# A change to a kernel

A Trainium2 kernel in raw Bass. Each change is traced through the code before it is run; then its result is given, and at the end why.

## The inputs

From the reference program:

~~~python
kernel_name = 'mk_conv_preact_d1_conv_nchw128_r4_0f927a'
~~~

The reference program's inputs, by name, type and shape:

~~~text
x: float32 [2, 32, 64, 64]
L0_conv_e0b0c1: float32 [32, 32, 3, 3]
L0_conv_e0b0c2: float32 [32, 32, 3, 3]
L0_conv_e0b1c1: float32 [32, 32, 3, 3]
L0_conv_e0b1c2: float32 [32, 32, 3, 3]
L0_conv_e1b0c1: float32 [32, 32, 3, 3]
L0_conv_e1b0c2: float32 [32, 32, 3, 3]
L0_conv_e1b0ds: float32 [32, 32, 1, 1]
L0_conv_e1b1c1: float32 [32, 32, 3, 3]
L0_conv_e1b1c2: float32 [32, 32, 3, 3]
L0_conv_e2b0c1: float32 [32, 32, 3, 3]
L0_conv_e2b0c2: float32 [32, 32, 3, 3]
L0_conv_e2b0ds: float32 [32, 32, 1, 1]
L0_conv_e2b1c1: float32 [32, 32, 3, 3]
L0_conv_e2b1c2: float32 [32, 32, 3, 3]
L0_conv_dec0w: float32 [32, 32, 2, 2]
L0_conv_dec1w: float32 [32, 32, 2, 2]
~~~

## The kernel

This version passes the check below. Parts that the changes do not touch are left out, as marked.

~~~python
from contextlib import ExitStack
from concourse import mybir
F32 = mybir.dt.float32
F32R = mybir.dt.float32r
BF16 = mybir.dt.bfloat16
ACT = mybir.ActivationFunctionType
ALU = mybir.AluOpType
IMAGES, CH, SIDE = 2, 32, 64
P = 4 * CH
BLOCKS = [SIDE // 2, SIDE // 4, SIDE // 8]
FRONT = [2, 2, 1]
EVEN_ROWS = [f + b + 1 for f, b in zip(FRONT, BLOCKS)]
EVEN_COLS = [38, 22, 12]
ODD_ROWS = [b + 1 for b in BLOCKS]
ODD_COLS = [BLOCKS[0] + 1, BLOCKS[1] + 1, BLOCKS[2] + 2]
FLAT_PITCH = BLOCKS[0] + 1
FLAT = (BLOCKS[0] + 2) * FLAT_PITCH + 2
ODD0_PITCH = 36
PITCH_1 = BLOCKS[1] + 1
FLAT_1 = (BLOCKS[1] + 2) * PITCH_1 + 2
RUN_1 = ODD_ROWS[1] * PITCH_1 + 1
EARLY_RUN = 8 * PITCH_1
ODD1_PITCH = BLOCKS[1] + 2
BN_SCALE = float(1.0 / (1.0 + 0.001) ** 0.5)
GN_EPS = 1e-5
BANK = 512
BANKS = 8
STATS = 6
STATS_ROWS = [(0, 10), (10, 12), (22, 10)]
VALUES = STATS * len(STATS_ROWS)
NORM_ROWS = [(0, 12), (12, 20)]
LOW_ROWS = [(12, 11), (23, 9)]
WARM_UP = [22, 14]
FILL = 2
DEC0_BANKS = [4, 5, 6, 7]
BY_ACT = {3, 7}
RAW_SLOTS = 4
RELU_SLOTS = 4
WEIGHTS = [
    ("e0b0c1", 4, 1.0), ("e0b0c2", 4, BN_SCALE ** 2), ("e0b1c1", 4, BN_SCALE), ("e0b1c2", 4, BN_SCALE),
    ("e1b0c1", 7, BN_SCALE), ("e1b0c2", 4, BN_SCALE), ("e1b0ds", 1, BN_SCALE),
    ("e1b1c1", 4, BN_SCALE), ("e1b1c2", 4, BN_SCALE),
    ("e2b0c1", 7, BN_SCALE), ("e2b0c2", 4, BN_SCALE), ("e2b0ds", 1, BN_SCALE),
    ("e2b1c1", 4, BN_SCALE), ("e2b1c2", 4, BN_SCALE),
    ("dec0w", 4, BN_SCALE), ("dec1w", 4, BN_SCALE ** 3),
]
STAGE_NAMES = [w[0] for w in WEIGHTS if not w[0].endswith("ds")]
STAGE = {name: s for s, name in enumerate(STAGE_NAMES)}
W_INDEX = {name: k for k, (name, _, _) in enumerate(WEIGHTS)}
WHOLE = [(1, 1), (1, 2), (2, 1), (2, 2), (0, 0)]
SIDES = [(0, 0, 2 * CH, 2 * CH, (0, 1)), (0, 2 * CH, 2 * CH, 2 * CH, (0, 2)),
         (1, 0, CH, CH, (1, 0)), (1, CH, 3 * CH, CH, (1, 0)),
         (1, 2 * CH, CH, CH, (2, 0)), (1, 3 * CH, 3 * CH, CH, (2, 0))]
SIDES_BY_ACT = {(1, 0): 2, (1, 1): 2, (2, 0): 3, (2, 1): 2}
class Stage:
    def __init__(self, name, kind, level, rows, residual=None, shortcut=None):
        self.name, self.kind, self.level, self.rows = name, kind, level, rows
        self.residual, self.shortcut = residual, shortcut
        self.together = level == 2 or kind in ("dec0", "dec1")
        self.direct = level > 0
        self.from_bank = self.direct and kind == "even"
        if kind in ("dec0", "dec1"):
            self.total = 2 if kind == "dec0" else 8
            return
        self.total = ODD_ROWS[level] if kind in ("odd", "down") else BLOCKS[level]
STAGES = [
    Stage("e0b0c1", "odd", 0, 11),
    Stage("e0b0c2", "even", 0, 16, residual="normed"),
    Stage("e0b1c1", "odd", 0, 11),
    Stage("e0b1c2", "even", 0, 16, residual="block0"),
    Stage("e1b0c1", "down", 1, 17),
    Stage("e1b0c2", "even", 1, 16, shortcut="e1b0ds"),
    Stage("e1b1c1", "odd", 1, 17),
    Stage("e1b1c2", "even", 1, 16, shortcut="identity"),
    Stage("e2b0c1", "down", 2, 9),
    Stage("e2b0c2", "even", 2, 8, shortcut="e2b0ds"),
    Stage("e2b1c1", "odd", 2, 9),
    Stage("e2b1c2", "even", 2, 8, shortcut="identity"),
    Stage("dec0w", "dec0", 1, 1),
    Stage("dec1w", "dec1", 0, 1),
]
RELU_WIDTH = STAGES[0].rows * ODD_COLS[0] + 1
class Piece:
    def __init__(self, stage, index, images, row, rows):
        self.stage, self.index, self.images, self.row, self.rows = stage, index, images, row, rows
def cut_pieces():
    pieces = []
    for s, stage in enumerate(STAGES):
        for images in [range(IMAGES)] if stage.together else [range(i, i + 1) for i in range(IMAGES)]:
            for row in range(0, stage.total, stage.rows):
                pieces.append(Piece(s, len(pieces), images, row, min(stage.rows, stage.total - row)))
    return pieces
PIECES = cut_pieces()
def last_piece(stage, images, last_row):
    return max(p.index for p in PIECES if p.stage == stage and p.images[0] <= images[-1]
               and images[0] <= p.images[-1] and p.row <= last_row)
def last_row_read(piece):
    stage = STAGES[piece.stage]
    end = piece.row + piece.rows - 1
    if stage.kind == "odd":
        return min(end, BLOCKS[stage.level] - 1)
    if stage.kind == "down":
        return min(2 * end, BLOCKS[stage.level - 1] - 1)
    if stage.kind == "even":
        return end + 1
    return BLOCKS[2] - 1 if stage.kind == "dec0" else piece.row // 4
def build(nc, x, consts, weights, out):
    ctx = ExitStack()
    with ctx:
        def sb(name, shape, dt=F32):
            return ctx.enter_context(nc.sbuf_tensor(name, shape, dt))
        def sem(name):
            return ctx.enter_context(nc.semaphore(name))
        x_sb = sb("x_sb", [P, IMAGES, 32, 32])
        normed = sb("normed", [P, IMAGES, 32, 32])
        block0 = sb("block0", [P, IMAGES, 32, 32])
        skip0 = sb("skip0", [P, 8, IMAGES, 2, 8, 8])
        skip1 = sb("skip1", [P, 2, 2, 2, IMAGES, 8, 8], F32R)
        result = sb("result", [P, 8, IMAGES * 2 * 64])
        split0 = sb("split0", [P, 2, IMAGES, 2, 2, FLAT_1], F32R)
        even = [None] + [sb(f"even{v}", [P, 2, IMAGES, EVEN_ROWS[v], EVEN_COLS[v]], F32R) for v in (1, 2)]
        odd0 = sb("odd0", [P, 2, IMAGES, ODD_ROWS[0], ODD0_PITCH], F32R)
        flat1 = odd0[:].rearrange("p h i r c -> p (h i r c)")[:, 0:2 * IMAGES * FLAT_1].rearrange(
            "p (h i n) -> p h i n", h=2, i=IMAGES)
        odd2 = sb("odd2", [P, 2, IMAGES, ODD_ROWS[2], ODD_COLS[2]], F32R)
        corner2 = sb("corner2", [P, 2, IMAGES, BLOCKS[2], BLOCKS[2]], F32R)
        odd1_size, corner1_size = 2 * IMAGES * ODD_ROWS[1] * ODD1_PITCH, 2 * IMAGES * BLOCKS[1] ** 2
        shared = sb("shared", [P, 3 * odd1_size + corner1_size], F32R)
        flat0 = shared[:, 0:2 * IMAGES * FLAT].rearrange("p (h i n) -> p h i n", h=2, i=IMAGES)
        sides_1 = shared[:, 0:4 * IMAGES * RUN_1].rearrange("p (s h i n) -> p s h i n", s=2, h=2, i=IMAGES)
        odd1 = shared[:, 2 * odd1_size:3 * odd1_size].rearrange("p (h i r c) -> p h i r c", h=2, i=IMAGES,
                                                                r=ODD_ROWS[1])
        corner1 = shared[:, 3 * odd1_size:3 * odd1_size + corner1_size].rearrange(
            "p (h i r c) -> p h i r c", h=2, i=IMAGES, r=BLOCKS[1])
        odd = [odd0[:, :, :, :, 0:ODD_COLS[0]], odd1[:, :, :, :, 0:ODD_COLS[1]], odd2[:]]
        corner = [corner1, corner2[:]]
        sides_flat = shared[:, 0:8 * ODD_ROWS[2] * ODD_COLS[2]]
        sides = [None, sides_1, sides_flat.rearrange("p (s h i r c) -> p s h i r c", s=2, h=2, i=IMAGES,
                                                     r=ODD_ROWS[2])]
        up = shared[:, 3 * odd1_size:3 * odd1_size + corner1_size].rearrange("p (h q n) -> p h q n", h=2, q=2)
        inside = [sb(f"inside{v}", [P, IMAGES if v == 2 else 1, ODD_ROWS[v], ODD_COLS[v]]) for v in range(3)]
        zeros = sb("zeros", [P, BANK // 2], BF16)
        relu = sb("relu", [P, RELU_SLOTS, RELU_WIDTH])
        raw = sb("raw", [P, RAW_SLOTS, max(m for _, m, _ in WEIGHTS), P])
        w_sb = [sb(f"w_{n}", [P, 2, m, P], F32R) for n, m, _ in WEIGHTS]
        same_channel = sb("same_channel", [P, P])
        quad_mask = sb("quad_mask", [P, 4])[:]
        eye_r = sb("eye_r", [P, P], F32R)
        stats = sb("stats", [P, IMAGES, VALUES])
        moments = sb("moments", [P, IMAGES, 2])
        eps4 = sb("eps4", [P, 2])
        scratch = sb("scratch", [P, IMAGES, 8])
        psum = ctx.enter_context(nc.psum_tensor("psum", [P, BANKS, BANK], F32))
        const_loaded = sem("const_loaded")
        eye_loaded = sem("eye_loaded")
        x_loaded = [[sem(f"x_loaded{i}_{h}") for h in range(len(STATS_ROWS))] for i in range(IMAGES)]
        w_loaded = [sem(f"w_loaded_{n}") for n, _, _ in WEIGHTS]
        zeros_set = sem("zeros_set")
        eye_ready = sem("eye_ready")
        ground_set = sem("ground_set")
        norm_step = sem("norm_step")
        stats_spread = sem("stats_spread")
        stats_summed = sem("stats_summed")
        moments_ready = sem("moments_ready")
        deviation = sem("deviation")
        scale_ready = sem("scale_ready")
        norm_ready = sem("norm_ready")
        norm_hi_first = sem("norm_hi_first")
        norm_hi = sem("norm_hi")
        norm_lo_first = sem("norm_lo_first")
        norm_lo = sem("norm_lo")
        w_hi = sem("w_hi")
        w_lo_first = sem("w_lo_first")
        w_lo = sem("w_lo")
        summed = sem("summed")
        relu_ready = sem("relu_ready")
        hi_ready = sem("hi_ready")
        lo_ready = sem("lo_ready")
        lo_kept = sem("lo_kept")
        hi_direct = sem("hi_direct")
        lo_direct = sem("lo_direct")
        dec0_summed = sem("dec0_summed")
        up_hi = sem("up_hi")
        up_lo = sem("up_lo")
        last_summed = sem("last_summed")
        corner_by_dve = sem("corner_by_dve")
        sides_by_act = sem("sides_by_act")
        sides_by_dve = sem("sides_by_dve")
        corner_ready = sem("corner_ready")
        skip1_ready = sem("skip1_ready")
        skip0_scaled = sem("skip0_scaled")
        skip0_added = sem("skip0_added")
        skip0_ready = sem("skip0_ready")
        result_relu = sem("result_relu")
        result_added = sem("result_added")
        result_ready = sem("result_ready")
        stored = sem("stored")
        def wait_w_lo(engine, k):
            if k == 0:
                engine.wait_ge(w_lo_first, 1)
            else:
                engine.wait_ge(w_lo, k)
        def even_inside(level, half, images, row, rows):
            f, b = FRONT[level], BLOCKS[level]
            at = even[level][:, half, images[0]:images[-1] + 1, f + row:f + row + rows, f:f + b]
            return at if len(images) > 1 else at[:, 0]
        def flat_inside(half, images, row, rows):
            start = (row + 1) * FLAT_PITCH + 1
            lines = flat0[:, half, images[0], start:start + rows * FLAT_PITCH]
            return lines.rearrange("p (r c) -> p r c", c=FLAT_PITCH)[:, :, 0:BLOCKS[0]]
        def plane_inside(half, image, i, j, row=0, rows=BLOCKS[1], start=0, count=P):
            first = (row + 1) * PITCH_1 + 1
            lines = split0[start:start + count, half, image, i, j, first:first + rows * PITCH_1]
            return lines.rearrange("p (r c) -> p r c", c=PITCH_1)[:, :, 0:BLOCKS[1]]
        def planes_inside(half, image, i, row, rows):
            first = (row + 1) * PITCH_1 + 1
            lines = split0[:, half, image, i, :, first:first + rows * PITCH_1]
            return lines.rearrange("p j (r c) -> p j r c", c=PITCH_1)[:, :, :, 0:BLOCKS[1]]
        def flat1_inside(half, image):
            lines = flat1[:, half, image, PITCH_1 + 1:PITCH_1 + 1 + BLOCKS[1] * PITCH_1]
            return lines.rearrange("p (r c) -> p r c", c=PITCH_1)[:, :, 0:BLOCKS[1]]
        def made_by(piece, half):
            stage = STAGES[piece.stage]
            if stage.direct:
                return lo_direct if half else hi_direct
            if half == 0:
                return hi_ready
            return lo_ready if stage.residual is None else lo_kept
        def wait_half(engine, index, half):
            signal = made_by(PIECES[index], half)
            engine.wait_ge(signal, sum(made_by(p, half) is signal for p in PIECES[:index + 1]))
        def wait_relu(engine, index):
            if STAGES[PIECES[index].stage].from_bank:
                wait_half(engine, index, 1)
            else:
                engine.wait_ge(relu_ready, sum(not STAGES[p.stage].from_bank for p in PIECES[:index + 1]))
        def bank_of(piece):
            return psum[:, piece.index % BANKS, :]
        def blocks_in(flat, piece):
            stage = STAGES[piece.stage]
            cols = ODD_COLS[stage.level] if stage.kind in ("odd", "down") else BLOCKS[stage.level]
            count = len(piece.images)
            if count == 1:
                return flat[:, 0:piece.rows * cols].rearrange("p (r c) -> p r c", c=cols)
            return flat[:, 0:count * piece.rows * cols].rearrange("p (i r c) -> p i r c", i=count, c=cols)
        def fp32_of(piece):
            if STAGES[piece.stage].residual is not None:
                return block0[:, piece.images[0], piece.row:piece.row + piece.rows, :]
            return blocks_in(relu[:, piece.index % RELU_SLOTS, :], piece)
        def split_of(piece, half):
            stage = STAGES[piece.stage]
            if stage.kind in ("odd", "down"):
                at = odd[stage.level][:, half, piece.images[0]:piece.images[-1] + 1,
                                      piece.row:piece.row + piece.rows, :]
                return at if len(piece.images) > 1 else at[:, 0]
            if stage.name == "e0b0c2":
                return flat_inside(half, piece.images, piece.row, piece.rows)
            if stage.name == "e1b0c2":
                return flat1_inside(half, piece.images[0])
            return even_inside(stage.level, half, piece.images, piece.row, piece.rows)
        def dec0_sums(row):
            return psum[:, DEC0_BANKS[2 * row]:DEC0_BANKS[2 * row] + 2, 0:128]
        def up_half(half, row):
            return up[:, half, row].rearrange("p (j n) -> p j n", j=2)
        def last_bank(n):
            return psum[:, n, 0:256]
        def skip0_of(n):
            return skip0[:, n].rearrange("p i j a b -> p (i j a b)")
        def side_copy(level, image, copy, run=(0, RUN_1)):
            side, to, start, count, (sy, sx) = copy
            f = FRONT[level - 1] - 2
            if level == 1:
                first = sy // 2 * PITCH_1 + sx // 2
                source = split0[start:start + count, :, image, sy % 2, sx % 2, first + run[0]:first + run[1]]
                return sides[level][to:to + count, side, :, image, run[0]:run[1]], source.bitcast(F32)
            else:
                source = even[level - 1][start:start + count, :, image, f + sy:f + sy + 2 * ODD_ROWS[level] - 1:2,
                                         f + sx:f + sx + 2 * ODD_COLS[level] - 1:2]
            return sides[level][to:to + count, side, :, image], source.bitcast(F32)
        def corner_copy(level, image, q):
            f, b, i, j = FRONT[level - 1], BLOCKS[level - 1], q // 2, q % 2
            if level == 1:
                first = PITCH_1 + 1
                source = split0[0:CH, :, image, i, j, first:first + BLOCKS[1] * PITCH_1].rearrange(
                    "p h (r c) -> p h r c", c=PITCH_1)[:, :, :, 0:BLOCKS[1]]
            else:
                source = even[level - 1][0:CH, :, image, f + i:f + b:2, f + j:f + b:2]
            return corner[level - 1][CH * q:CH * q + CH, :, image], source.bitcast(F32)
        def source_of_level(level, image):
            return last_piece(STAGE["e0b1c2" if level == 1 else "e1b1c2"], [image], BLOCKS[level - 1] - 1)
        LEVEL0 = [p for p in PIECES if STAGES[p.stage].level == 0 and STAGES[p.stage].kind != "dec1"]
        LAST = [p for p in PIECES if STAGES[p.stage].kind == "dec1"]
        DEC0 = [p for p in PIECES if STAGES[p.stage].kind == "dec0"]
        spare = result[:].rearrange("p n c -> p (n c)")
        eye = spare[:, 4 * P:5 * P]
        spread = spare[:, 5 * P:5 * P + IMAGES * 4 * VALUES].rearrange("p (i q s) -> p i q s", i=IMAGES, q=4)
        block = ctx.enter_context(nc.Block())
        @block.sync
        def _(sp):
            def load_x(image):
                for n, (row, rows) in enumerate(STATS_ROWS):
                    sp.dma_start(x_sb[:, image, row:row + rows, :],
                                 x[:, image, row:row + rows, :]).then_inc(x_loaded[image][n], 16)
            load_x(0)
            sp.dma_start(same_channel[:], consts[:, 0:P]).then_inc(const_loaded, 16)
            for k, (name, products, _) in enumerate(WEIGHTS):
                if k >= RAW_SLOTS:
                    wait_w_lo(sp, k - RAW_SLOTS)
                sp.dma_start(raw[:, k % RAW_SLOTS, 0:products, :], weights[k][:]).then_inc(w_loaded[k], 16)
                if k == 0:
                    load_x(1)
                if k == 1:
                    sp.dma_start(eye, consts[:, P + 4:]).then_inc(eye_loaded, 16)
            stores = [(0, 1), (1, 1), (2, 2), (4, 2), (6, 2)]
            for first, count in stores:
                done = range(first + count)
                sp.wait_ge(result_ready, len([n for n in done if n not in BY_ACT]))
                if any(n in BY_ACT for n in done):
                    sp.wait_ge(result_added, len([n for n in done if n in BY_ACT]))
                sp.dma_start(out[:, first:first + count], result[:, first:first + count]).then_inc(stored, 16)
            sp.wait_ge(stored, 16 * len(stores))
        @block.gpsimd
        def _(pool):
            first = FLAT_PITCH + 1
            every = flat0.bitcast(F32).rearrange("p h i n -> p (h i) n")
            pool.memset(every[:, :, 0:first], 0.0)
            pool.memset(every[:, :, BLOCKS[0] * FLAT_PITCH + first - 1:], 0.0)
            pool.memset(every[:, :, first - 1 + FLAT_PITCH:BLOCKS[0] * FLAT_PITCH + 1:FLAT_PITCH],
                        0.0).then_inc(zeros_set, 1)
            def ground_1(lines):
                pool.memset(lines[:, :, 0:PITCH_1 + 1], 0.0)
                pool.memset(lines[:, :, (BLOCKS[1] + 1) * PITCH_1:], 0.0)
                pool.memset(lines[:, :, 2 * PITCH_1:(BLOCKS[1] + 1) * PITCH_1:PITCH_1], 0.0).then_inc(zeros_set, 1)
            ground_1(split0[:].bitcast(F32).rearrange("p h i a b n -> p (h i a b) n"))
            for v in (1, 2):
                f, b = FRONT[v], BLOCKS[v]
                maps = even[v][:].bitcast(F32).rearrange("p h i r c -> p (h i) r c")
                pool.memset(maps[:, :, 0:f, :], 0.0)
                pool.memset(maps[:, :, f + b:, :], 0.0)
                pool.memset(maps[:, :, f:f + b, 0:f], 0.0)
                pool.memset(maps[:, :, f:f + b, f + b:], 0.0).then_inc(zeros_set, 1)
            for image in range(IMAGES):
                pool.wait_ge(norm_ready, 2 * image + 2)
                pool.wait_ge(norm_hi, image + 1)
                for row, rows in LOW_ROWS:
                    pool.tensor_tensor(flat_inside(1, [image], row, rows), normed[:, image, row:row + rows, :],
                                       flat_inside(0, [image], row, rows).bitcast(F32),
                                       ALU.subtract).then_inc(norm_lo, 1)
            for piece in LEVEL0:
                if STAGES[piece.stage].residual is None:
                    wait_half(pool, piece.index, 0)
                    pool.tensor_tensor(split_of(piece, 1), fp32_of(piece), split_of(piece, 0).bitcast(F32),
                                       ALU.subtract).then_inc(lo_ready, 1)
            pool.wait_ge(summed, last_piece(STAGE["e0b1c2"], range(IMAGES), BLOCKS[0] - 1) + 1)
            ground_1(flat1.bitcast(F32).rearrange("p h i n -> p (h i) n"))
            wait_half(pool, last_piece(STAGE["e1b0c1"], range(IMAGES), 0), 1)
            for image in range(IMAGES):
                pool.wait_ge(skip0_scaled, image + 1)
                pool.tensor_tensor(normed[:, image], normed[:, image], x_sb[:, image], ALU.add).then_inc(skip0_added, 1)
            wait_half(pool, source_of_level(2, IMAGES - 1), 1)
            pool.wait_ge(corner_by_dve, 1)
            for i in range(2):
                for j in range(2):
                    first = FRONT[1]
                    source = even[1][:, :, :, first + i:first + BLOCKS[1]:2, first + j:first + BLOCKS[1]:2]
                    last = pool.tensor_copy(skip1[:, :, i, j], source.bitcast(F32))
                last.then_inc(skip1_ready, 1)
            for count, n in enumerate(sorted(BY_ACT)):
                pool.wait_ge(skip0_ready, IMAGES)
                pool.wait_ge(result_relu, count + 1)
                pool.tensor_tensor(result[:, n], result[:, n], skip0_of(n), ALU.add).then_inc(result_added, 1)
        @block.scalar
        def _(act):
            def weights_hi(k):
                _, products, scale = WEIGHTS[k]
                act.wait_ge(w_loaded[k], 16)
                act.activation(w_sb[k][:, 0], raw[:, k % RAW_SLOTS, 0:products, :], ACT.Copy,
                               scale=scale).then_inc(w_hi, 1)
            def gather_corners(level, image, quadrants=range(4)):
                for q in quadrants:
                    last = act.activation(*corner_copy(level, image, q), ACT.Copy)
                if quadrants[-1] == 3:
                    last.then_inc(corner_ready, 1)
            def gather_sides(level, image):
                wait_half(act, source_of_level(level, image), 1)
                for copy in SIDES[:SIDES_BY_ACT[level, image]]:
                    target, source = side_copy(level, image, copy)
                    last = act.activation(target, source, ACT.Copy)
                last.then_inc(sides_by_act, 1)
            act.wait_ge(ground_set, 1)
            act.activation(scratch[:, 0, 7:8], eps4[:, 0:1], ACT.Sqrt)
            for image in range(IMAGES):
                act.wait_ge(moments_ready, image + 1)
                act.activation(scratch[:, image, 0:1], moments[:, image, 1:2], ACT.Sqrt,
                               bias=eps4[:, 0:1], scale=4.0).then_inc(deviation, 1)
                if image == 0:
                    weights_hi(0)
                    act.wait_ge(zeros_set, 1)
                act.wait_ge(scale_ready, image + 1)
                row, rows = NORM_ROWS[1]
                act.activation(flat_inside(0, [image], row, rows), x_sb[:, image, row:row + rows, :],
                               ACT.Identity, bias=scratch[:, image, 6:7],
                               scale=scratch[:, image, 5:6]).then_inc(norm_hi, 1)
            act.wait_ge(eye_loaded, 16)
            act.activation(eye_r[:], eye, ACT.Copy).then_inc(eye_ready, 1)
            for piece in LEVEL0:
                wait_relu(act, piece.index)
                if STAGES[piece.stage].name == "e0b1c2":
                    for i in range(2):
                        last = act.activation(planes_inside(0, piece.images[0], i, piece.row // 2, piece.rows // 2),
                                              fp32_of(piece)[:, i::2].rearrange("p r (c b) -> p b r c", b=2), ACT.Relu)
                    last.then_inc(hi_ready, 1)
                else:
                    act.activation(split_of(piece, 0), fp32_of(piece), ACT.Relu).then_inc(hi_ready, 1)
                if piece.index + 1 < len(WEIGHTS):
                    weights_hi(piece.index + 1)
                if piece is LEVEL0[-3]:
                    gather_sides(1, 0)
                if piece is LEVEL0[-2]:
                    gather_corners(1, 0)
            def scale_skip0(image):
                act.activation(normed[:, image], block0[:, image], ACT.Relu, scale=BN_SCALE).then_inc(skip0_scaled, 1)
            wait_half(act, LEVEL0[-2].index, 1)
            for copy in SIDES[:SIDES_BY_ACT[1, 1]] + SIDES[-1:]:
                act.activation(*side_copy(1, 1, copy, (0, EARLY_RUN)), ACT.Copy)
            wait_half(act, LEVEL0[-1].index, 1)
            for copy in SIDES[:SIDES_BY_ACT[1, 1]]:
                last = act.activation(*side_copy(1, 1, copy, (EARLY_RUN, RUN_1)), ACT.Copy)
            last.then_inc(sides_by_act, 1)
            scale_skip0(0)
            gather_corners(1, 1)
            scale_skip0(1)
            gather_sides(2, 0)
            gather_corners(2, 0)
            gather_sides(2, 1)
            gather_corners(2, 1, range(3, 4))
            for image in range(IMAGES):
                act.wait_ge(skip0_added, image + 1)
                for q in range(4):
                    for i in range(2):
                        row = 2 * i + q // 2
                        source = normed[:, image, row::4, q % 2::2].rearrange("p a (b j) -> p a j b", j=2)
                        target = skip0[:, 4 * i + q, image].rearrange("p j a b -> p a j b")
                        last = act.activation(target, source, ACT.Copy)
                last.then_inc(skip0_ready, 1)
            for row in range(2):
                act.wait_ge(dec0_summed, row + 1)
                act.activation(up_half(0, row), dec0_sums(row), ACT.Relu).then_inc(up_hi, 1)
            for n in sorted(BY_ACT):
                act.wait_ge(last_summed, n // 4 + 1)
                act.activation(result[:, n], last_bank(n), ACT.Relu).then_inc(result_relu, 1)
        @block.vector
        def _(dve):
            steps = [0]
            def step(instruction):
                steps[0] += 1
                instruction.then_inc(norm_step, 1)
                dve.wait_ge(norm_step, steps[0])
            def weights_lo(k):
                _, products, scale = WEIGHTS[k]
                dve.wait_ge(w_hi, k + 1)
                dve.scalar_tensor_tensor(out=w_sb[k][:, 1], in0=raw[:, k % RAW_SLOTS, 0:products, :], scalar=scale,
                                         in1=w_sb[k][:, 0].bitcast(F32), op0=ALU.mult,
                                         op1=ALU.subtract).then_inc(w_lo, 1)
            def add_stats(image):
                for n, (row, rows) in enumerate(STATS_ROWS):
                    dve.wait_ge(x_loaded[image][n], 16)
                    last = dve.bn_stats(stats[:, image, STATS * n:STATS * (n + 1)], x_sb[:, image, row:row + rows, :])
                step(last)
                dve.tensor_tensor(spread[:, image], stats[:, image].unsqueeze(1).to_broadcast([P, 4, VALUES]),
                                  quad_mask.unsqueeze(2).to_broadcast([P, 4, VALUES]),
                                  ALU.mult).then_inc(stats_spread, 1)
            def norm_rows(image, part):
                row, rows = NORM_ROWS[part]
                dve.tensor_scalar(normed[:, image, row:row + rows, :], x_sb[:, image, row:row + rows, :],
                                  moments[:, image, 0:1], scratch[:, image, 5:6], ALU.subtract,
                                  ALU.mult).then_inc(norm_ready, 1)
            def norm(image):
                dve.wait_ge(stats_summed, image + 1)
                dve.bn_aggr(moments[:, image], psum[:, BANKS - 1, 0:4 * VALUES]).then_inc(moments_ready, 1)
                mean, s = moments[:, image, 0:1], scratch[:, image]
                dve.wait_ge(moments_ready, image + 1)
                step(dve.tensor_scalar(s[:, 1:2], moments[:, image, 1:2], 4.0, 4.0 * GN_EPS, ALU.mult, ALU.add))
                dve.reciprocal(s[:, 3:4], s[:, 1:2]).then_inc(norm_step, 1)
                steps[0] += 1
                dve.wait_ge(deviation, image + 1)
                step(dve.reciprocal(s[:, 2:3], s[:, 0:1]))
                step(dve.scalar_tensor_tensor(out=s[:, 5:6], in0=s[:, 3:4], scalar=s[:, 0:1], in1=s[:, 2:3],
                                              op0=ALU.mult, op1=ALU.add))
                if image == 0:
                    dve.wait_ge(zeros_set, 1)
                row, rows = NORM_ROWS[0]
                dve.tensor_scalar(flat_inside(0, [image], row, rows), x_sb[:, image, row:row + rows, :], mean,
                                  s[:, 5:6], ALU.subtract, ALU.mult).then_inc(norm_hi_first, 1)
                dve.tensor_scalar(s[:, 6:7], s[:, 5:6], mean, -1.0, ALU.mult, ALU.mult).then_inc(scale_ready, 1)
                if image == 0:
                    dve.wait_ge(w_hi, 1)
                    dve.tensor_tensor(w_sb[0][:, 1], raw[:, 0, 0:4, :], w_sb[0][:, 0].bitcast(F32),
                                      ALU.subtract).then_inc(w_lo_first, 1)
            def norm_lo_rows(image):
                row, rows = NORM_ROWS[0]
                norm_rows(image, 0)
                dve.wait_ge(norm_ready, image * len(NORM_ROWS) + 1)
                dve.wait_ge(norm_hi_first, image + 1)
                dve.tensor_tensor(flat_inside(1, [image], row, rows), normed[:, image, row:row + rows, :],
                                  flat_inside(0, [image], row, rows).bitcast(F32),
                                  ALU.subtract).then_inc(norm_lo_first, 1)
                norm_rows(image, 1)
            dve.memset(zeros[:], 0.0)
            dve.memset(quad_mask, 0.0)
            dve.memset(eps4[:], 4.0 * GN_EPS).then_inc(ground_set, 1)
            def masks(levels):
                for v in levels:
                    last = dve.memset(inside[v][:], 1.0)
                step(last)
                for v in levels:
                    b = BLOCKS[v]
                    for m in range(IMAGES if v == 2 else 1):
                        mask = inside[v][:, m]
                        dve.memset(mask[0:64, 0, 0:b + 1], 0.0)
                        dve.memset(mask[64:128, b, 0:b + 1], 0.0)
                        if ODD_COLS[v] > b + 1:
                            dve.memset(mask[:, :, b + 1:], 0.0)
                        for i in range(2):
                            dve.memset(mask[64 * i:64 * i + 32, 1 - i:b + 1 - i, 0:1], 0.0)
                            last = dve.memset(mask[64 * i + 32:64 * i + 64, 1 - i:b + 1 - i, b:b + 1], 0.0)
                step(last)
            def side_copies(level, image, first, count):
                for copy in SIDES[first:first + count]:
                    last = dve.tensor_copy(*side_copy(level, image, copy))
                if first + count == len(SIDES):
                    last.then_inc(sides_by_dve, 1)
            def side_starts():
                wait_half(dve, LEVEL0[-2].index, 1)
                first = SIDES_BY_ACT[1, 1]
                for copy in SIDES[first:-1]:
                    dve.tensor_copy(*side_copy(1, 1, copy, (0, EARLY_RUN)))
            def side_rests():
                first = SIDES_BY_ACT[1, 1]
                for copy in SIDES[first:]:
                    last = dve.tensor_copy(*side_copy(1, 1, copy, (EARLY_RUN, RUN_1)))
                last.then_inc(sides_by_dve, 1)
            masks([0])
            for q in range(4):
                last = dve.memset(quad_mask[CH * q:CH * q + CH, q:q + 1], 1.0)
            step(last)
            add_stats(0)
            norm(0)
            add_stats(1)
            norm_lo_rows(0)
            norm(1)
            norm_lo_rows(1)
            for piece in PIECES[:DEC0[0].index]:
                stage = STAGES[piece.stage]
                image, rows = piece.images[0], slice(piece.row, piece.row + piece.rows)
                dve.wait_ge(summed, piece.index + 1)
                sums = blocks_in(bank_of(piece), piece)
                if stage.residual is None and not stage.from_bank and piece.index >= RELU_SLOTS:
                    before = PIECES[piece.index - RELU_SLOTS]
                    wait_half(dve, before.index, 1)
                if stage.kind in ("odd", "down"):
                    mask = inside[stage.level][:] if len(piece.images) > 1 else inside[stage.level][:, 0, rows, :]
                for target, signal in ([(split_of(piece, 0), hi_direct)] if stage.direct else []) + \
                        ([] if stage.from_bank else [(fp32_of(piece), relu_ready)]):
                    if stage.kind in ("odd", "down"):
                        last = dve.scalar_tensor_tensor(out=target, in0=sums, scalar=0.0, in1=mask,
                                                        op0=ALU.max, op1=ALU.mult)
                    elif stage.residual == "normed":
                        dve.wait_ge(norm_ready, 2 * image + 2)
                        last = dve.tensor_tensor(target, normed[:, image, rows, :], sums, ALU.add)
                    elif stage.residual == "block0":
                        last = dve.scalar_tensor_tensor(out=target, in0=block0[:, image, rows, :], scalar=0.0,
                                                        in1=sums, op0=ALU.max, op1=ALU.add)
                    else:
                        last = dve.tensor_scalar(target, sums, 0.0, None, ALU.max)
                    last.then_inc(signal, 1)
                if 0 < piece.index < len(WEIGHTS):
                    weights_lo(piece.index)
                if piece is LEVEL0[7]:
                    masks([1, 2])
                if piece is LEVEL0[-2]:
                    wait_half(dve, LEVEL0[-3].index, 1)
                    side_copies(1, 0, 2, 2)
                if stage.direct:
                    if not stage.from_bank:
                        wait_relu(dve, piece.index)
                    wait_half(dve, piece.index, 0)
                    lo, hi = split_of(piece, 1), split_of(piece, 0).bitcast(F32)
                    if stage.from_bank:
                        for one in range(len(piece.images)) if len(piece.images) > 1 else [slice(None)]:
# ... lines 591 to 638 left out
            def products(target, terms, first=True, final=True, skip=False):
                for n, (w, moving) in enumerate(terms):
                    last = pe.matmul(target, w, moving, start=(first and n == 0),
                                     stop=(final and n == len(terms) - 1), skip_group_check=skip)
                return last
            def wait_source(piece, half):
                last = last_row_read(piece)
                if piece.stage == 0:
                    second = last >= NORM_ROWS[1][0]
                    pe.wait_ge(norm_lo_first if half else norm_hi_first, piece.images[0] + 1)
                    if second and half:
                        pe.wait_ge(norm_lo, 2 * piece.images[0] + (1 if last < sum(LOW_ROWS[0]) else 2))
                    elif second:
                        pe.wait_ge(norm_hi, piece.images[0] + 1)
                else:
                    wait_half(pe, last_piece(piece.stage - 1, piece.images, last), half)
            def sum_stats(image):
                pe.wait_ge(stats_spread, image + 1)
                pe.wait_ge(const_loaded, 16)
                pe.matmul(psum[:, BANKS - 1, 0:4 * VALUES], same_channel[:, 0:P],
                          spread[:, image].rearrange("p q s -> p (q s)"),
                          start=True, stop=True).then_inc(stats_summed, 1)
            def warm_up(count, bank=BANKS - 2):
                for _ in range(count):
                    pe.matmul(psum[:, bank, 0:256], zeros[:, 0:P], zeros[:, 0:256], start=True, stop=True)
            def dec1_round(row, part, moving, first=False, final=False):
                w = w_sb[W_INDEX["dec1w"]]
                for q in range(4):
                    lines = slice(CH * q, CH * q + CH)
                    last = pe.matmul(last_bank(4 * row + q), w[lines, part, q],
                                     moving[lines, row].rearrange("p (j i n) -> p i j n", j=2, i=IMAGES),
                                     start=first, stop=final, skip_group_check=True)
                return last
            skip_flat = skip1[:].rearrange("p h r j i a b -> p h r (j i a b)")
            skip_rounds = [(0, 0), (1, 0), (0, 1)]
            def skip_round(row, n):
                part, half = skip_rounds[n]
                dec1_round(row, part, skip_flat[:, half], first=(n == 0))
# ... lines 677 to 813 left out
            def dec0_round(quadrants, part, moving, first=False, final=False):
                for q in quadrants:
                    lines = slice(CH * q, CH * q + CH)
                    last = pe.matmul(psum[:, DEC0_BANKS[q], 0:128], w[lines, part, q], moving[lines],
                                     start=first, stop=final, skip_group_check=True)
                return last
# ... lines 820 to 845 left out
def blocks_of(image_map):
    n, c, h, w = image_map.shape
    return image_map.reshape(n, c, h // 2, 2, w // 2, 2).transpose(3, 5, 1, 0, 2, 4).reshape(4 * c, n, h // 2, w // 2)
def conv_blocks(w, stride):
    import numpy as np
    shifts = stride + 1
    packed = np.zeros((2, 2, w.shape[1], shifts, shifts, 2, 2, w.shape[0]), w.dtype)
    for i, s, o in np.ndindex(2, shifts, 2):
        dy = 2 * s + i - stride * o - (stride - 1)
        for j, t, p in np.ndindex(2, shifts, 2):
            dx = 2 * t + j - stride * p - (stride - 1)
            if 0 <= dy < 3 and 0 <= dx < 3:
                packed[i, j, :, s, t, o, p, :] = w[:, :, dy, dx].T
    return packed.reshape(4 * w.shape[1], shifts * shifts, 4 * w.shape[0])
def pack_sides(packed):
    import numpy as np
    whole = [packed[:, 3 * sy + sx] for sy, sx in WHOLE]
    pairs = np.zeros((P, 2, P), packed.dtype)
    for side, to, start, count, (sy, sx) in SIDES:
        pairs[to:to + count, side] = packed[start:start + count, 3 * sy + sx]
    return np.concatenate([np.stack(whole, 1), pairs], 1)
def shortcut_blocks(w):
    import numpy as np
    packed = np.zeros((4, w.shape[1], 1, 4, w.shape[0]), w.dtype)
    for q in range(4):
        packed[q, :, 0, q, :] = w[:, :, 0, 0].T
    return packed.reshape(4 * w.shape[1], 1, 4 * w.shape[0])
def deconv_blocks(w):
    import numpy as np
    packed = np.zeros((4, w.shape[0], 4, 4 * w.shape[1]), w.dtype)
    for q in range(4):
        packed[q, :, q, :] = w.transpose(0, 2, 3, 1).reshape(w.shape[0], -1)
    return packed.reshape(4 * w.shape[0], 4, 4 * w.shape[1])
def kernel(**inputs):
# ... lines 880 to 901 left out
    ap = {n: nc.dram_tensor(n, a.shape, F32, kind="ExternalInput").ap() for n, a in arrays.items()}
    out = nc.dram_tensor("out", (P, 8, IMAGES * 2 * 64), F32, kind="ExternalOutput").ap()
# ... lines 904 to 908 left out
~~~

## The check

Each version is built for the chip and then run in the instruction-level simulator with its race detector on. The run must end, and the outputs must be finite and agree with the reference within bounds. A version can fail by a data race, a semaphore race, a deadlock, NaN or inf, wrong values, a read of memory that it has not written, or a refusal by the build. The simulator fills memory that was never written with NaN and refuses most reads of bytes that still belong to an earlier tile.

## Change 1, to the kernel above

~~~diff
--- before.py
+++ after.py
@@ -146,6 +146,7 @@
         same_channel = sb("same_channel", [P, P])
         quad_mask = sb("quad_mask", [P, 4])[:]
         eye_r = sb("eye_r", [P, P], F32R)
+        touched = sb("touched", [P, 2])
         stats = sb("stats", [P, IMAGES, VALUES])
         moments = sb("moments", [P, IMAGES, 2])
         eps4 = sb("eps4", [P, 2])
@@ -155,6 +156,7 @@
         eye_loaded = sem("eye_loaded")
         x_loaded = [[sem(f"x_loaded{i}_{h}") for h in range(len(STATS_ROWS))] for i in range(IMAGES)]
         w_loaded = [sem(f"w_loaded_{n}") for n, _, _ in WEIGHTS]
+        w_touched = sem("w_touched")
         zeros_set = sem("zeros_set")
         eye_ready = sem("eye_ready")
         ground_set = sem("ground_set")
@@ -387,6 +389,7 @@
                     target, source = side_copy(level, image, copy)
                     last = act.activation(target, source, ACT.Copy)
                 last.then_inc(sides_by_act, 1)
+            act.dma_start(touched[:], weights[0][:, 0, 0:2]).then_inc(w_touched, 16)
             act.wait_ge(ground_set, 1)
             act.activation(scratch[:, 0, 7:8], eps4[:, 0:1], ACT.Sqrt)
             for image in range(IMAGES):
~~~

### Trace

1. The diff, hunk by hunk.
- Hunk 1 adds the SBUF tensor `touched`, [128, 2] fp32, between `eye_r` and `stats`.
- Hunk 2 adds the semaphore `w_touched`.
- Hunk 3 adds `act.dma_start(touched[:], weights[0][:, 0, 0:2]).then_inc(w_touched, 16)` as the first instruction on ScalarE's queue. It reads DRAM `weights[0]`, writes `touched` and increments `w_touched`.

2. Space. `touched` takes 2 × 4 = 8 bytes per partition. Is the total near the limit? Bytes per partition:
- `x_sb`, `normed`, `block0`, `skip0`, `skip1`, `result`: 6 × 8192 = 49152.
- `split0`: `FLAT_1` = 18 × 17 + 2 = 308; 16 × 308 × 4 = 19712.
- `even1`: 4 × 19 × 22 × 4 = 6688; `even2`: 4 × 10 × 12 × 4 = 1920.
- `odd0`: 4 × 33 × 36 × 4 = 19008; `odd2`: 1440; `corner2`: 1024.
- `shared`: (3 × 1224 + 1024) × 4 = 18784.
- `inside`: 4356 + 1156 + 720 = 6232; `zeros`: 512.
- `relu`: 4 × 364 × 4 = 5824; `raw`: 4 × 7 × 128 × 4 = 14336.
- `w_sb`: 12 entries of 4, two of 7, two of 1, so 64 × 1024 = 65536.
- `same_channel`, `quad_mask`, `eye_r`, `stats`, `moments`, `eps4`, `scratch`: 512 + 16 + 512 + 144 + 16 + 8 + 64 = 1272.

The sum is 211440. The Trainium skill, "SBUF — State Buffer", gives about 208 KiB usable, which leaves about 1,400 bytes. With `touched` the sum is 211448, leaving about 1,400. The tensors number 40 before the change: a padding to 32 bytes each would cost under 1280, and most sizes are already multiples of 32. The new tensor fits. The later tensors move by a multiple of 4 bytes, so fp32 alignment holds.

3. Semaphore count. The printed lines declare 2 + 6 + 16 for loads and about 37 others, roughly 61; one more is far below 256.

4. Operand legality. `weights[0]` belongs to `e0b0c1`, with 4 products; the sync load `raw[:, 0, 0:4, :]` from `weights[0][:]` gives it shape [128, 4, 128]. The slice `[:, 0, 0:2]` is [128, 2], matching `touched`. Both are F32 (`ap` declares every input `F32`), so no cast is needed and ScalarE's hardware-descriptor queue may issue it. The last dimension is contiguous, 8 bytes; 128 rows over 16 engines give 8 descriptors each plus the completion one. The increment is 16, a multiple of 16, as a DMA requires. Indices 0 and 0:2 lie inside the tensor.

5. Does the source race? `sp.dma_start(raw[:, 0, 0:4, :], weights[0][:])` reads the same DRAM bytes with nothing ordering the two. Both are reads, and `weights[0]` is an `ExternalInput`. The only DRAM writes printed are the stores to `out`. These two reads make no hazard.

6. Does the destination race? `touched` is a new name with its own allocation, not a view of `result` or `shared`. The diff adds exactly one use, the DMA write. The omitted lines date from before the change, when the name did not exist. So it has one writer and no reader; the NaN fill before the write reaches no instruction.

7. `w_touched`. It starts at 0, climbs to 16 through one DMA, and no instruction waits on it or clears it. A semaphore race needs a wait that different increments can meet, or a wait or clear unordered with an increment; with zero waits neither exists. A deadlock cannot hang on it either.

8. Neighbours on ScalarE. Nothing comes before the DMA, and it has no wait of its own. After it come `act.wait_ge(ground_set, 1)` and the `Sqrt` that reads `eps4` into `scratch[:, 0, 7:8]`; neither touches `touched`. The counts `deviation`, `w_hi` and `norm_hi` keep their increments. `weights_hi(0)` still waits on `w_loaded[0]` at 16, which only the sync DMA raises. Only the timing shifts, by the issue of one DMA.

9. Is the DMA still in flight at the kernel's end? No wait covers it: the final wait, `sp.wait_ge(stored, 16 * len(stores))` = 80, counts only stores. The Trainium skill, "DMA: Bandwidth & Descriptors", puts the fixed cost of a DMA near 2 µs and warns that completion is not in issue order. This transfer is 1 KiB, issued before any wait, while the stores follow all 14 stages. No semaphore proves it landed, and the Trainium skill does not say how an unwaited DMA at the end is treated. The tensor is freed only when `ctx` exits, after the block, and no printed allocation reuses its bytes. The launch lines of `kernel` are left out.

10. Weighing. No fault is certain: space fits with about 1.5 KiB spare, the operands are legal, and no computed value changes. The riskiest new access is the unwaited write to `touched`; the line `touched = sb("touched", [P, 2])` closes it, giving private bytes that nothing else accesses. The residual risks are an objection to the unwaited completion, then allocation padding. The outputs should stay those of the passing version, so the forecast is a pass.

Verdict before the run: it passes the check (chance of passing: 88 in 100).

### Result

The version failed with a semaphore race.

~~~text
SemaphoreRace: The program ends on core 0 but no engine of the core is ordered after these semaphore increments. Wait for each on core 0 before the program ends (a plain Pool drain also waits for Pool's own DMAs):
  semaphore $124 w_touched: Activation (I-173) (incremented it to 16)
~~~

## Trying a fix

Step 9 already saw that no wait covers the DMA; the message makes that the fault: Activation's I-173 raises `w_touched` ($124) to 16 and no engine is ordered after it. The repair needs a wait for 16 before the end; SP's tail, beside the `stored` wait, delays no ScalarE work.

~~~diff
--- before.py
+++ after.py
@@ -322,4 +322,5 @@
                 sp.dma_start(out[:, first:first + count], result[:, first:first + count]).then_inc(stored, 16)
             sp.wait_ge(stored, 16 * len(stores))
+            sp.wait_ge(w_touched, 16)
         @block.gpsimd
         def _(pool):
~~~

The added wait orders SP after the only increment of `w_touched`, to 16, as the existing wait does for `stored`. The DMA waits on nothing, so the new wait cannot close a cycle, and it comes after all of SP's loads and stores. No space, operand or value changes. The remaining risk is a second fault that the first report hid, which the trace's checks of bytes and shapes make unlikely. Chance of passing: 97 in 100.

The patched version passed the check.

The pass confirms that one wait for 16 at SP's tail cures the fault, in the simulator and not on a chip. All of change 1 stays, and the wait holds back no load, store or compute instruction. By the message's wording, which asks for a wait on the core, the end of ScalarE's block would serve as well, but that was not run. The run does not show that anything needs the data in `touched`.

## Why change 1 failed

The deciding rule comes from the message: some engine of the core must be ordered after a DMA's semaphore increments before the program ends, even where nothing reads the data. The Trainium skill's "DMA: Bandwidth & Descriptors" supports it in part: the ordering an author has is a wait for the full completion count.

Every printed DMA before the change had one: `x_loaded`, `const_loaded`, `w_loaded`, `eye_loaded` and `stored` are each waited for.

The trace in hindsight. Step 7 went wrong: "with zero waits neither exists". It assumed that only waits and clears need ordering against an increment; the program's end does too. Step 9 found the gap ("No semaphore proves it landed") but closed it on the bytes of `touched`, not on the semaphore. Step 10 kept it only as a residual risk, "an objection to the unwaited completion". Listing the printed DMAs with their waits would have shown the new one as the only one without a wait.

Step 2 miscounted: `skip1` holds 1024 elements per partition, 4096 bytes, not 8192. The sum is 207344, then 207352 with `touched`, leaving about 5,500 of about 212,800, so the "about 1.5 KiB spare" of step 10 is too low; the conclusion that the tensor fits stands. There are 42 SBUF tensors before the change, not 40. The padding risk named in step 10 is not a fault; the patched version keeps `touched` and passes. Step 3 only estimated the other semaphores; an exact count gives 40, for a total of 64 before the change.

To carry over. When a raw Bass change adds a `dma_start`, with a new semaphore or an existing one, find what orders some engine of the core after its increments before the program ends, even if nothing reads the destination. A wait for the full count does that, which is 16 for a semaphore that one DMA raises once by 16; by the message, a plain Pool drain also does it for Pool's own DMAs. The race detector reports a DMA increment that no engine is ordered after as a semaphore race.
